# A change to a kernel

A Trainium2 kernel in Tile for eight cores. Each change is traced through the code before it is run; then its result is given, and at the end why.

## The inputs

From the reference program:

~~~python
kernel_name = 'mk_conv_preact_d2_conv_nchw128_cc8285'
~~~

The reference program's inputs, by name, type and shape, before any split over the cores:

~~~text
x: bfloat16 [8, 128, 128, 128]
L0_conv_f: bfloat16 [12]
L1_conv_a1: bfloat16 [1, 128, 64, 2]
L1_conv_b1: bfloat16 [64, 128, 32, 2]
L1_conv_c1: bfloat16 [32, 64, 32, 2]
L1_conv_d1: bfloat16 [32, 64, 1, 2]
L1_conv_a2: bfloat16 [1, 128, 64, 2]
L1_conv_b2: bfloat16 [64, 128, 32, 2]
L1_conv_c2: bfloat16 [32, 64, 32, 2]
L1_conv_d2: bfloat16 [32, 64, 1, 2]
~~~

## The kernel

This version passes the check below.

~~~python
from contextlib import ExitStack
import ml_dtypes
import numpy as np
import concourse.bass as bass
from concourse import mybir
from concourse.kernels.custom_comms.mesh import tile_mesh_alltoall_device
from concourse.libnrt import CoreAddress, get_dma_mask_from_physical, logical_to_physical_core_id
BF = mybir.dt.bfloat16
F32 = mybir.dt.float32
AF = mybir.ActivationFunctionType
ALU = mybir.AluOpType
AX = mybir.AxisListType
GROUPS = [list(range(8))]
WIN = (0, 118, 138)
QWIN = (0, 4, 9, 13)
OCOL = ((0, 59, 0), (59, 118, 0), (118, 128, 49))
def input_shard_spec():
    q = ("core_b", "hbm")
    return {
        "x": (("core_a", "core_b", "hbm"), None, None, None),
        "L1_conv_c1": (None, q, None, None),
        "L1_conv_c2": (None, q, None, None),
    }
def _slot_kx():
    kx = np.zeros(128)
    for s in range(8):
        for t in range(16):
            kx[s * 16 + t] = 16 * s + t if s < 4 else -(16 * (7 - s) + t + 1)
    return kx
def _consts():
    n = np.arange(128)
    w = 2 * np.pi / 128
    parts = {}
    parts["flip"] = np.eye(128)[::-1]
    parts["ident"] = np.eye(128)
    kk = np.arange(65)
    parts["fh"] = np.concatenate([np.cos(w * np.outer(n, kk)), -np.sin(w * np.outer(n, kk[1:64]))], 1)
    ky = np.arange(64)
    c, s = np.cos(w * np.outer(n, ky)), np.sin(w * np.outer(n, ky))
    hv = (slice(0, 32), slice(32, 64))
    parts["mr"] = np.concatenate([m for z in hv for m in (c[:, z], -s[:, z], c[:, z], -s[:, z])], 1)
    parts["mi"] = np.concatenate([m for z in hv for m in (s[:, z], c[:, z], -s[:, z], -c[:, z])], 1)
    kx = _slot_kx()
    hp = n.reshape(4, 4, 8).transpose(1, 0, 2).reshape(-1)
    parts["fc"] = np.cos(w * np.outer(kx, hp))
    parts["fs"] = np.sin(w * np.outer(kx, hp))
    al = np.where(ky == 0, 1.0, 2.0)[:, None] / 16384
    rc, rs = al * np.cos(w * np.outer(ky, n)), -al * np.sin(w * np.outer(ky, n))
    parts["rw"] = np.concatenate([rc, rs], 0)
    parts["g4"] = (n[:, None] // 4 == n[None, :] // 4).astype(float)
    off, o = {}, 0
    for k in parts:
        off[k] = (o, o + parts[k].shape[1])
        o += parts[k].shape[1]
    return np.concatenate(list(parts.values()), 1).astype(ml_dtypes.bfloat16), off
class Evac:
    def __init__(self, nc):
        self.nc, self.a, self.v = nc, 0.0, 0.0
    def pick(self, n):
        ca, cv = 0.833 * n + 60, 1.04 * n + 75
        if self.a + ca <= self.v + cv:
            self.a += ca
            return True
        self.v += cv
        return False
    def copy(self, out, in_, n, scale=None):
        nc = self.nc
        if self.pick(n):
            nc.scalar.activation(out, in_, AF.Copy, scale=1.0 if scale is None else scale)
        elif scale is None:
            nc.vector.tensor_copy(out, in_)
        else:
            nc.vector.tensor_scalar(out, in_, scale, None, op0=ALU.mult)
    def pair(self, moves):
        nc = self.nc
        ca, cv = (sum(r * n + k for _, _, n in moves) for r, k in ((0.833, 60), (1.04, 75)))
        act = self.a + ca <= self.v + cv
        if act:
            self.a += ca
        else:
            self.v += cv
        for out, in_, _ in moves:
            if act:
                nc.scalar.activation(out, in_, AF.Copy)
            else:
                nc.vector.tensor_copy(out, in_)
    def relu(self, out, in_, n, scale):
        nc = self.nc
        if self.pick(n):
            nc.scalar.activation(out, in_, AF.Relu, scale=scale)
        else:
            nc.vector.tensor_scalar(out, in_, 0.0, scale, op0=ALU.max, op1=ALU.mult)
def kernel(tc, ins, outs):
    eng = mybir.EngineType
    with tc.manual_schedule(engines={eng.PE, eng.Activation, eng.DVE, eng.Pool, eng.SP}):
        _body(tc, ins, outs[0])
def _in_turn(items):
    for _, unit in sorted(items, key=lambda it: it[0]):
        unit()
def _body(tc, ins, out):
    nc = tc.nc
    xin = ins["x"]
    c1n, off1 = _consts()
    zeros = nc.inline_tensor(np.zeros((2, 256), ml_dtypes.bfloat16), name="zeros")
    pad = nc.dram_tensor("padded_taps", [520], BF)
    ctab1 = nc.inline_tensor(c1n, name="ctab1")
    x1d = nc.dram_tensor("x1_scratch", [128, 128, 128], BF)
    ev = Evac(nc)
    mm = nc.tensor.matmul
    with ExitStack() as top:
        kp = top.enter_context(tc.sbuf_pool(name="keep", bufs=1))
        big_a = kp.tile([128, 16384], BF, name="big_a")
        big_b = kp.tile([128, 16384], BF, name="big_b")
        big_e = kp.tile([128, 16384], BF, name="big_e")
        cst1 = kp.tile([128, c1n.shape[1]], BF, name="cst1")
        C = {k: cst1[:, a:b] for k, (a, b) in off1.items()}
        ones = kp.tile([128, 1], BF, name="ones")
        ones32 = kp.tile([128, 128], F32, name="ones32")
        epst = kp.tile([128, 1], F32, name="epst")
        gt = kp.tile([128, 2, 16, 64], BF, name="gt")
        bt = kp.tile([128, 16, 2, 128], BF, name="bt")
        ma_r = kp.tile([128, 256], BF, name="ma_r")
        ma_i = kp.tile([128, 256], BF, name="ma_i")
        q2 = kp.tile([128, 128], F32, name="q2")
        r2 = kp.tile([128, 1], F32, name="r2")
        m2 = kp.tile([128, 1], F32, name="m2")
        xv = big_a[:].rearrange("p (c w) -> p c w", c=128)
        a1v = big_b[:].rearrange("p (k c) -> p k c", k=128)
        def wgen(pp, tag, ch, q):
            y0 = 8 * ch
            wc = (big_e if ch % 2 == 0 else big_a)[:].rearrange("p (f r i) -> p f r i", f=128, r=2)
            pss = [pp.tile([128, 2, 256], F32, name="pw", tag=tag, bufs=6) for _ in range(2)]
            for e in range(2):
                for hf in range(2):
                    sl = slice(64 * hf, 64 * hf + 64)
                    mm(pss[hf][:, e, :], bt[sl, q, e, :], gt[sl, :, :, y0 : y0 + 8], start=True, stop=True)
            for hf in range(2):
                i0 = 4 * q + 2 * hf
                ev.copy(wc[:, :, :, i0 : i0 + 2], pss[hf][:].rearrange("p e (r f) -> p f r e", r=2), 512)
        with tc.sbuf_pool(name="pa", bufs=2) as pa, tc.psum_pool(name="pps", bufs=2) as pp:
            ue = pa.tile([128, 394], BF, name="ue", bufs=1)
            uf = pa.tile([128, 266], BF, name="uf", bufs=1)
            tf = pa.tile([128, 118], BF, name="tf", bufs=1)
            def row(q, n0, n, src):
                q.dma_start(out=bass.AP(pad, n0, [[1, n]]), in_=src)
            row(nc.scalar, 254, 12, bass.AP(ins["L0_conv_f"][:].tensor, 0, [[1, 12]]))
            row(nc.scalar, 0, 254, zeros[0, :254])
            row(nc.gpsimd, 266, 254, zeros[1, :254])
            def load_x(g, q):
                q.dma_start(out=xv[:, 8 * g : 8 * g + 8, :], in_=xin[0, 8 * g : 8 * g + 8].rearrange("c h w -> h c w"))
            load_x(0, nc.sync)
            nc.scalar.preload_act_table(AF.Sqrt)
            nc.scalar.dma_start(out=cst1[:], in_=ctab1[:, :])
            load_x(1, nc.sync)
            nc.sync.dma_start(out=uf[:], in_=bass.AP(pad, 0, [[2, 128], [1, 266]]))
            nc.sync.dma_start(out=tf[:], in_=bass.AP(pad, 138, [[1, 128], [1, 118]]))
            for g in range(2, 4):
                load_x(g, nc.sync)
            pid = nc.partition_id()
            for g in range(4, 16):
                load_x(g, nc.sync)
            a_nat = pa.tile([128, 64, 2], BF, name="a_nat", bufs=1)
            b_nat = pa.tile([128, 64, 32, 2], BF, name="b_nat", bufs=1)
            c_nat = pa.tile([32, 16, 32, 2], BF, name="c_nat", bufs=1)
            d_nat = pa.tile([64, 64, 2], BF, name="d_nat", bufs=1)
            def load_w(n, rev):
                nc.sync.dma_start(out=a_nat[:], in_=ins[f"L1_conv_a{n}"][0])
                csrc = ins[f"L1_conv_c{n}"][:]
                if rev:
                    csrc = bass.AP(csrc.tensor, 15 * 64, [[1024, 32], [-64, 16], [2, 32], [1, 2]])
                nc.sync.dma_start(out=c_nat[:], in_=csrc)
                for h in range(2):
                    nc.sync.dma_start(
                        out=d_nat[32 * h : 32 * h + 32], in_=ins[f"L1_conv_d{n}"][:].rearrange("k y u r -> k y (u r)")
                    )
                nc.sync.dma_start(out=b_nat[:], in_=ins[f"L1_conv_b{n}"][:].rearrange("i c j r -> c i j r"))
            with tc.If(pid < 4) as cmp:
                load_w(1, False)
            with cmp.Else():
                load_w(2, True)
            tw = pa.tile([128, 99], BF, name="tw", bufs=1)
            el = pa.tile([128, 128], BF, name="el", bufs=1)
            nc.vector.memset(ones[:], 1.0)
            nc.vector.memset(ones32[:], 1.0)
            nc.vector.memset(epst[:], 1e-5)
            mean = pa.tile([128, 32], F32, name="mean", bufs=1)
            rstd = pa.tile([128, 32], F32, name="rstd", bufs=1)
            def square(g, tag, act=False):
                sq = pa.tile([128, 8, 128], BF, name=tag, bufs=3 if tag == "sq" else 2)
                xg = xv[:, 8 * g : 8 * g + 8, :]
                if act:
                    ev.a += 905
                    nc.scalar.activation(sq[:], xg, AF.Square)
                else:
                    nc.gpsimd.tensor_tensor(sq[:], xg, xg, op=ALU.mult)
                return sq
            sums = pa.tile([128, 2, 128], F32, name="sums", bufs=1)
            def gn1_sums(g, sq):
                ps = pp.tile([128, 512], F32, name="pst", tag="po")
                for j in range(8):
                    mm(ps[:, j : j + 1], xv[:, 8 * g + j, :], ones[:], start=True, stop=True)
                for j in range(8):
                    mm(ps[:, 8 + j : 9 + j], sq[:, j, :], ones[:], start=True, stop=True)
                nc.vector.tensor_copy(
                    sums[:, :, 8 * g : 8 * g + 8], ps[:, :16].rearrange("p (s c) -> p s c", s=2)
                )
            def gn1_steps(g0, n):
                ng, k0 = 2 * n, 2 * g0
                mv, rv = mean[:, k0 : k0 + ng], rstd[:, k0 : k0 + ng]
                t = {}
                def a():
                    pt = pp.tile([128, 2, 8 * n], F32, name="ps_tot", tag="po")
                    mm(pt[:], ones32[:], sums[:, :, 8 * g0 : 8 * (g0 + n)], start=True, stop=True)
                    t["g"] = pa.tile([128, 2, ng], F32, name="gsum")
                    nc.vector.tensor_reduce(
                        t["g"][:], pt[:].rearrange("p s (g k) -> p s g k", k=4), axis=AX.X, op=ALU.add
                    )
                def b():
                    nc.vector.tensor_scalar(mv, t["g"][:, 0, :], 1.0 / 65536, None, op0=ALU.mult)
                def c():
                    t["m"] = pa.tile([128, ng], F32, name="msq")
                    nc.vector.tensor_tensor(t["m"][:], mv, mv, op=ALU.mult)
                def d():
                    t["v"] = pa.tile([128, ng], F32, name="var")
                    nc.vector.scalar_tensor_tensor(
                        t["v"][:], t["g"][:, 1, :], 1.0 / 65536, t["m"][:], op0=ALU.mult, op1=ALU.subtract
                    )
                def e():
                    nc.vector.tensor_scalar(t["v"][:], t["v"][:], 0.0, None, op0=ALU.max)
                def f():
                    nc.scalar.activation(t["v"][:], t["v"][:], AF.Sqrt, bias=epst[:])
                def h():
                    nc.vector.reciprocal(rv, t["v"][:])
                return [a, b, c, d, e, f, h]
            xns = {}
            def center(g, engine):
                xn = xns[g] = pa.tile([128, 8, 128], BF, name="xn")
                if engine is nc.vector:
                    for j in range(2):
                        sl, k = slice(4 * j, 4 * j + 4), 2 * g + j
                        engine.tensor_scalar(
                            xn[:, sl, :],
                            xv[:, 8 * g + 4 * j : 8 * g + 4 * j + 4, :],
                            mean[:, k : k + 1],
                            None,
                            op0=ALU.subtract,
                        )
                    return
                engine.tensor_tensor(
                    xn[:].rearrange("p (a b) w -> p a (b w)", a=2),
                    xv[:, 8 * g : 8 * g + 8, :].rearrange("p (a b) w -> p a (b w)", a=2),
                    mean[:, 2 * g : 2 * g + 2].unsqueeze(2).to_broadcast([128, 2, 512]),
                    op=ALU.subtract,
                )
            sq0 = square(0, "sq", act=True)
            gn1_sums(0, sq0)
            sqs = [square(1, "sq", act=True)]
            uw = pa.tile([128, 3, 128], BF, name="uw", bufs=1)
            pu = pp.tile([128, 512], F32, name="pu", tag="pm", bufs=6)
            pv = pp.tile([128, 512], F32, name="pv", tag="pm", bufs=6)
            for u in range(3):
                mm(pu[:, 128 * u : 128 * u + 128], uf[:, WIN[u] : WIN[u] + 128], C["flip"], start=True, stop=True)
            mm(pv[:, :59], C["flip"], tf[:, 0:118:2], start=True, stop=True)
            for q in range(4):
                c0 = 2 + 32 * q
                mm(pv[:, 59 + 10 * q : 69 + 10 * q], C["flip"], tf[:, c0 : c0 + 20 : 2], start=True, stop=True)
            mm(pv[:, 128:394], C["flip"], uf[:], start=True, stop=True)
            steps = gn1_steps(0, 1)
            steps[0]()
            steps[1]()
            center(0, nc.vector)
            nc.scalar.activation(uw[:].rearrange("p u h -> p (u h)"), pu[:, :384], AF.Copy)
            nc.vector.tensor_copy(tw[:], pv[:, :99])
            pe = pp.tile([128, 512], F32, name="pe", tag="pm", bufs=6)
            for u, (o0, o1, t0) in enumerate(OCOL):
                mm(pe[:, o0:o1], uw[:, u, :], tw[:, t0 : t0 + o1 - o0], start=True, stop=True)
            nc.vector.tensor_copy(ue[:, :266], pv[:, 128:394])
            nc.vector.tensor_scalar(ue[:, 266:394], pe[:, :128], 2.0, None, op0=ALU.mult)
            nc.scalar.activation(el[:], pe[:, :128], AF.Copy, scale=0.02)
            for step in steps[2:]:
                step()
            sqs += [square(g, "sq", act=True) for g in (2, 3)]
            def weight_units():
                units = []
                wt = {}
                def prep():
                    md = wt["md"] = pa.tile([64, 2, 64], BF, name="md", bufs=1)
                    nc.gpsimd.tensor_copy(md[0:32, 0, :], d_nat[0:32, :, 0])
                    nc.gpsimd.tensor_copy(md[0:32, 1, :], d_nat[0:32, :, 1])
                    nc.gpsimd.tensor_copy(md[32:64, 0, :], d_nat[32:64, :, 1])
                    nc.gpsimd.tensor_scalar(md[32:64, 1, :], d_nat[32:64, :, 0], -1.0, None, op0=ALU.mult)
                    sg = wt["sg"] = pa.tile([128, 2], F32, name="sg", bufs=1)
                    nc.gpsimd.memset(sg[:], -1.0)
                    nc.gpsimd.memset(sg[0:32, 0:1], 1.0)
                    sg2 = wt["sg2"] = pa.tile([128, 1], F32, name="sg2", bufs=1)
                    nc.gpsimd.memset(sg2[:], -1.0)
                    nc.gpsimd.memset(sg2[0:64, :], 1.0)
                    cp = wt["cp"] = pa.tile([32, 16, 2, 32], BF, name="cp", bufs=1)
                    nc.gpsimd.tensor_copy(cp[:], c_nat[:].rearrange("j t k r -> j t r k"))
                    ap = wt["ap"] = pa.tile([128, 2, 64], BF, name="ap", bufs=1)
                    nc.gpsimd.tensor_copy(ap[:], a_nat[:].rearrange("o i r -> o r i"))
                    wt["bp"] = pa.tile([128, 16, 2, 2, 64], BF, name="bp", bufs=1)
                    wt["st"] = pa.tile([64, 16, 2, 2, 32], BF, name="st", bufs=1)
                units.append(prep)
                def bperm(h, e, r):
                    def f():
                        nc.gpsimd.tensor_copy(
                            wt["bp"][:, :, e, h, 32 * r : 32 * r + 32],
                            b_nat[:].rearrange("c (q z) j r -> c q z j r", z=4)[:, :, 2 * h + e, :, r],
                        )
                    return f
                units += [bperm(h, e, r) for h in range(2) for e in range(2) for r in range(2)]
                def s_unit(rj, t0):
                    def f():
                        i32 = C["ident"][0:32, 0:32]
                        cp, st = wt["cp"], wt["st"]
                        ps = pp.tile([128, 512], F32, name="ps_s", tag="pm", bufs=6)
                        psv = ps[:64, :256].rearrange("p (t j) -> p t j", t=8)
                        for t in range(8):
                            if rj == 0:
                                mm(psv[:, t, :], cp[:, t0 + t].rearrange("j r k -> j (r k)"), i32, start=True, stop=True)
                            else:
                                mm(psv[0:32, t, :], cp[:, t0 + t, 1, :], i32, start=True, stop=True)
                                mm(psv[32:64, t, :], cp[:, t0 + t, 0, :], i32, start=True, stop=True)
                        ev.copy(
                            st[:, t0 : t0 + 8, :, rj, :],
                            psv.unsqueeze(2).to_broadcast([64, 8, 2, 32]),
                            512,
                            scale=wt["sg"][:64, rj : rj + 1],
                        )
                    return f
                units += [s_unit(rj, t0) for rj in range(2) for t0 in (0, 8)]
                def g_unit(q):
                    def f():
                        ps = pp.tile([128, 512], F32, name="ps_g", tag="pm", bufs=6)
                        for t in range(4):
                            mm(
                                ps[:, 128 * t : 128 * t + 128],
                                wt["st"][:, 4 * q + t].rearrange("p a b j -> p (a b j)"),
                                wt["md"][:].rearrange("p r y -> p (r y)"),
                                start=True,
                                stop=True,
                            )
                        ev.copy(
                            gt[:, :, 4 * q : 4 * q + 4, :].rearrange("p r t y -> p t r y"),
                            ps[:].rearrange("p (t r y) -> p t r y", t=4, r=2),
                            512,
                        )
                    return f
                units += [g_unit(q) for q in range(4)]
                def b_unit(q):
                    def f():
                        ps = pp.tile([128, 512], F32, name="ps_b", tag="pm", bufs=6)
                        for n in range(4):
                            mm(
                                ps[:, 128 * n : 128 * n + 128],
                                wt["bp"][:, q + n // 2, n % 2].rearrange("c h f -> c (h f)"),
                                C["ident"],
                                start=True,
                                stop=True,
                            )
                        ev.copy(bt[:, q : q + 2].rearrange("p a b c -> p (a b c)"), ps[:], 512)
                    return f
                units += [b_unit(q) for q in range(0, 16, 2)]
                def a_unit():
                    ap, sg2 = wt["ap"], wt["sg2"]
                    ps = pp.tile([128, 512], F32, name="ps_a", tag="pm", bufs=6)
                    mm(ps[:, 0:128], ap[:].rearrange("o r i -> o (r i)"), C["ident"], start=True, stop=True)
                    mm(ps[0:64, 128:256], ap[:, 1, :], C["ident"], start=True, stop=True)
                    mm(ps[64:128, 128:256], ap[:, 0, :], C["ident"], start=True, stop=True)
                    ev.copy(ma_r[:, 0:128], ps[:, 0:128], 128, scale=sg2[:])
                    ev.copy(ma_r[:, 128:256], ps[:, 128:256], 128)
                    ev.copy(ma_i[:, 0:128], ps[:, 128:256], 128, scale=-1.0)
                    ev.copy(ma_i[:, 128:256], ps[:, 0:128], 128, scale=sg2[:])
                units.append(a_unit)
                return units
            at, alt, zt, bst, b3t = {}, {}, {}, {}, {}
            def s1(g, j):
                if j == 0:
                    at[g] = pa.tile([128, 8 * 266], BF, name="a")
                    alt[g] = pa.tile([128, 8, 128], BF, name="al", bufs=3)
                ps = pp.tile([128, 394], F32, name="p1", tag="pm", bufs=6)
                mm(ps[:], xns[g][:, j, :], ue[:], start=True, stop=True)
                ev.pair([(at[g][:, 266 * j : 266 * j + 266], ps[:, :266], 266), (alt[g][:, j, :], ps[:, 266:394], 128)])
            def s2(g, i):
                if i == 0:
                    zt[g] = pa.tile([128, 18, 266], BF, name="z")
                    bst[g] = pa.tile([128, 2, 1064], BF, name="bs")
                s = min(118 * i, 2000)
                ps = pp.tile([128, 266], F32, name="py", tag="pm", bufs=6)
                mm(ps[:], at[g][:, s : s + 128], ue[:, :266], start=True, stop=True)
                ev.relu(zt[g][:, i, :], ps[:], 266, 3.96)
            def s3(g, blk, u):
                nb = 354 if blk < 2 else 351
                ps = pp.tile([128, 354], F32, name="pb", tag="pm", bufs=6)
                for k in range(6):
                    i = 6 * blk + k
                    n, t0 = (59, 0) if i < 17 else (56, 3)
                    mm(
                        ps[:, 59 * k : 59 * k + n],
                        zt[g][:, i, WIN[u] : WIN[u] + 128],
                        tw[:, t0 : t0 + n],
                        start=True,
                        stop=True,
                    )
                ev.copy(bst[g][:, u, 354 * blk : 354 * blk + nb], ps[:, :nb], nb)
            def s3r(g):
                b3 = b3t[g] = pa.tile([128, 295], BF, name="b3")
                ps = pp.tile([128, 295], F32, name="pr", tag="pm", bufs=6)
                for k in range(5):
                    for q in range(4):
                        i = QWIN[q] + k
                        n, t0 = (59, 0) if i < 17 else (56, 3)
                        mm(
                            ps[32 * q : 32 * q + 32, 59 * k : 59 * k + n],
                            zt[g][:, i, 234:266],
                            tw[:, t0 : t0 + n],
                            start=True,
                            stop=True,
                        )
                ev.copy(b3[:, :292], ps[:, :292], 292)
            po = {}
            def s4(g, k):
                if k % 4 == 0:
                    po[g] = pp.tile([128, 4, 128], F32, name="po4", tag="po")
                ps = po[g]
                i = k % 4
                mm(ps[:, i, :], alt[g][:, k, :], el[:], start=True, stop=False)
                for u, (o0, o1, t0) in enumerate(OCOL[:2]):
                    mm(
                        ps[:, i, o0:o1],
                        bst[g][:, u, 133 * k : 133 * k + 128],
                        tw[:, t0 : t0 + o1 - o0],
                        start=False,
                        stop=False,
                    )
                q = k // 2
                f0 = 133 * k - 59 * QWIN[q]
                mm(
                    ps[:, i, 118:128],
                    b3t[g][:, f0 : f0 + 128],
                    tw[:, 59 + 10 * q : 69 + 10 * q],
                    start=False,
                    stop=True,
                )
                if i == 3:
                    xs = xv[:, 8 * g + k - 3 : 8 * g + k + 1, :]
                    n = 2 * g + k // 4
                    nc.vector.scalar_tensor_tensor(xs, ps[:], rstd[:, n : n + 1], xs, op0=ALU.mult, op1=ALU.add)
                    ev.v += 607
            def f1(g, j):
                c0 = 8 * g + j
                ps = pp.tile([128, 4, 128], F32, name="pf1", tag="po")
                for i in range(4):
                    mm(ps[:, i, :], xv[:, c0 + i, :], C["fh"], start=True, stop=True)
                ev.copy(a1v[:, :, c0 : c0 + 4], ps[:].rearrange("p c k -> p k c"), 512)
            sq2 = {}
            def post(g):
                nc.sync.dma_start(
                    out=x1d[8 * g : 8 * g + 8].rearrange("c h w -> h c w"), in_=xv[:, 8 * g : 8 * g + 8, :]
                )
                sq2[g] = square(g, "sq2")
            def q2sum(g):
                ps = pp.tile([128, 512], F32, name="pq", tag="po")
                for j in range(8):
                    mm(ps[:, j : j + 1], sq2[g][:, j, :], ones[:], start=True, stop=True)
                nc.vector.tensor_copy(q2[:, 8 * g : 8 * g + 8], ps[:, :8])
                ev.v += 120
            def warm(n):
                pd = pp.tile([128, 512], F32, name="pd", tag="po")
                for _ in range(n):
                    mm(pd[:], C["ident"], cst1[:, :512], start=True, stop=True)
            wu = weight_units()
            gsq = {}
            for tick in range(19):
                it = []
                def put(pos, f, *a):
                    it.append((pos, lambda: f(*a)))
                g = tick
                if g < 16:
                    for j in range(8):
                        put((j + 0.5) / 8, s1, g, j)
                if tick == 0:
                    for k in (1, 2, 3):
                        put(0.1 + 0.1 * k, gn1_sums, k, sqs[k - 1])
                for t0, n, g0, p0, dp in ((0, 3, 1, 0.5, 0.05), (2, 4, 4, 0.31, 0.06), (7, 8, 8, 0.05, 0.1)):
                    if tick == t0:
                        for k, step in enumerate(gn1_steps(g0, n)):
                            put(p0 + dp * k, step)
                if g + 1 < 16:
                    put(0.6 if tick == 0 else 0.52, center, g + 1, nc.gpsimd)
                for pair, t0 in ((4, 0), (6, 1), (8, 2), (10, 3), (12, 4), (14, 5)):
                    for k in range(2):
                        if tick == t0:
                            pos = (0.01, 0.95)[k] if tick == 0 else 0.01 + 0.5 * k
                            act = k == 1 and tick > 0
                            put(pos, lambda g=pair + k, act=act: gsq.__setitem__(g, square(g, "sq", act=act)))
                        if tick == t0 + 1:
                            put(0.08 + 0.13 * k, lambda g=pair + k: gn1_sums(g, gsq[g]))
                g = tick - 1
                if 0 <= g < 16:
                    for i in range(18):
                        put((i + 0.5) / 18, s2, g, i)
                    for u in range(2):
                        put(0.44 + 0.1 * u, s3, g, 0, u)
                        put(0.78 + 0.1 * u, s3, g, 1, u)
                g = tick - 2
                if 0 <= g < 16:
                    for u in range(2):
                        put(0.11 + 0.08 * u, s3, g, 2, u)
                    put(0.07, s3r, g)
                    for k in range(4):
                        put(0.25 + 0.04 * k, s4, g, k)
                        put(0.47 + 0.04 * k, s4, g, 4 + k)
                    put(0.66, f1, g, 0)
                    put(0.87, f1, g, 4)
                    put(0.91, post, g)
                g = tick - 3
                if 0 <= g < 16:
                    put(0.2, q2sum, g)
                if tick == 18:
                    put(0.19, warm, 2)
                if tick >= 17:
                    for k in range(8 if tick == 17 else 4):
                        q = k if tick == 17 else 8 + k
                        put((k + 0.3) / 8, wgen, pp, "pm", 0, q)
                if 5 <= tick < 14 and wu:
                    for k in range(3):
                        if wu:
                            put(0.3 + 0.3 * k, wu.pop(0))
                _in_turn(it)
            pq = pp.tile([128, 512], F32, name="pq2", tag="po")
            mm(pq[:, 0:1], a1v[:, 0, :], ones[:], start=True, stop=True)
            mm(pq[:, 1:2], q2[:], ones32[:, 0:1], start=True, stop=True)
            s2t = pa.tile([128, 2], F32, name="s2t", bufs=1)
            nc.vector.tensor_copy(s2t[:], pq[:, :2])
            ev.v += 1500
            wgen(pp, "pm", 0, 12)
            g4 = pa.tile([128, 128], F32, name="g4", bufs=1)
            nc.vector.tensor_copy(g4[:], C["g4"])
            pt = pp.tile([128, 512], F32, name="pt2", tag="po")
            warm(1)
            mm(pt[:, :2], g4[:], s2t[:], start=True, stop=True)
            wgen(pp, "pm", 0, 13)
            warm(5)
            mv2 = pa.tile([128, 2], F32, name="mv2", bufs=1)
            nc.vector.tensor_scalar(mv2[:], pt[:, :2], 1.0 / 65536, None, op0=ALU.mult)
            v2 = pa.tile([128, 1], F32, name="v2", bufs=1)
            nc.vector.tensor_tensor(v2[:], mv2[:, 0:1], mv2[:, 0:1], op=ALU.mult)
            nc.vector.tensor_tensor(v2[:], mv2[:, 1:2], v2[:], op=ALU.subtract)
            nc.vector.tensor_scalar(v2[:], v2[:], 0.0, None, op0=ALU.max)
            nc.scalar.activation(v2[:], v2[:], AF.Sqrt, bias=epst[:])
            nc.vector.reciprocal(r2[:], v2[:])
            nc.vector.tensor_scalar(m2[:], mv2[:, 0:1], -16384.0, None, op0=ALU.mult)
        pb = top.enter_context(tc.sbuf_pool(name="pb", bufs=2, reuse_waits="tile"))
        big_c = pb.tile([128, 16384], BF, name="big_c", bufs=1)
        big_d = pb.tile([128, 16384], BF, name="big_d", bufs=1)
        xf = big_c[:].rearrange("p (z l f) -> p z l f", z=2, l=128)
        with tc.psum_pool(name="pbp", bufs=2, reuse_waits="tile") as pp:
            def f2(z, i):
                ks = [0] if i < 0 else list(range(4 * i + 1, 4 * i + 5))
                ps = pp.tile([128, 4, 128], F32, name="pf2", tag="pw", bufs=6)
                cols = slice(128 * z, 128 * z + 128)
                for j, k in enumerate(ks):
                    edge = k in (0, 64)
                    mm(ps[:, j, :], a1v[:, k, :], C["mr"][:, cols], start=True, stop=edge)
                    if not edge:
                        mm(ps[:, j, :], a1v[:, 64 + k, :], C["mi"][:, cols], start=False, stop=True)
                if i < 0:
                    nc.vector.tensor_scalar(xf[:, z, 0, :], ps[:, 0, 0:64], r2[:], None, op0=ALU.mult)
                    if z == 0:
                        nc.vector.tensor_scalar(
                            xf[:, 0, 0, 0:1], ps[:, 0, 0:1], m2[:], r2[:], op0=ALU.add, op1=ALU.mult
                        )
                    return
                k0 = 4 * i + 1
                l0 = (7 - (4 * i) // 16) * 16 + (4 * i) % 16
                if i < 15:
                    pos = xf[:, z, k0 : k0 + 4, :]
                    both = bass.AP(pos.tensor, pos.offset, [pos.ap[0], [64 * (l0 - k0), 2], *pos.ap[1:]])
                    ev.copy(both, ps[:].rearrange("p k (s f) -> p s k f", s=2), 512, scale=r2[:])
                else:
                    nc.vector.tensor_scalar(xf[:, z, k0 : k0 + 3, :], ps[:, :3, 0:64], r2[:], None, op0=ALU.mult)
                    nc.vector.tensor_scalar(xf[:, z, l0 : l0 + 4, :], ps[:, :, 64:128], r2[:], None, op0=ALU.mult)
            for z in range(2):
                for i in range(-1, 16):
                    f2(z, i)
                    if z == 0 and i in (2, 6):
                        wgen(pp, "pw", 0, 14 + (i == 6))
                    if z == 1 and i % 2:
                        wgen(pp, "pw", 1, (i + 1) // 2)
                half = slice(8192 * z, 8192 * z + 8192)
                tile_mesh_alltoall_device(
                    tc,
                    big_d[:, half].rearrange("p (s f) -> p s f", s=8),
                    big_c[:, half].rearrange("p (s f) -> p s f", s=8),
                    replica_groups=GROUPS,
                )
            xr = big_d[:].rearrange("p (z b t r y) -> p z t y r b", z=2, b=8, t=16, r=2)
            osend = big_b[:].rearrange("p (h o r y) -> p h o r y", h=8, o=128, r=2)
            pts = {}
            def mix(ch, y2):
                wc = (big_e if ch % 2 == 0 else big_a)[:].rearrange("p (f m) -> p f m", f=128)
                if y2 == 0:
                    pts[ch] = pb.tile([128, 8, 2, 8, 16], BF, name="pt", bufs=3)
                ps = pp.tile([128, 512], F32, name="pmx", tag="px" if ch < 7 else "pw", bufs=2 if ch < 7 else 6)
                for n in range(32):
                    t, y = n // 2, 2 * y2 + n % 2
                    mm(
                        ps[:, 16 * n : 16 * n + 16],
                        wc[:, t * 8 + y],
                        xr[:, ch // 4, t, 8 * (ch % 4) + y],
                        start=True,
                        stop=True,
                    )
                ev.copy(
                    pts[ch][:, 2 * y2 : 2 * y2 + 2].rearrange("p y r b t -> p y (r b) t"),
                    ps[:].rearrange("p (t y m) -> p y m t", t=16, y=2),
                    512,
                )
            def astage(ch, y2):
                ps = pp.tile([128, 2, 256], F32, name="pa2", tag="px" if ch < 7 else "pw", bufs=2 if ch < 7 else 6)
                for e in range(2):
                    for ri, ma in ((0, ma_r), (1, ma_i)):
                        mm(
                            ps[:, e, :],
                            pts[ch][:, 2 * y2 + e, ri].rearrange("p b t -> p (b t)"),
                            ma[:],
                            start=ri == 0,
                            stop=ri == 1,
                        )
                ev.copy(osend[:, ch, :, :, 2 * y2 : 2 * y2 + 2], ps[:].rearrange("p e (r o) -> p o r e", r=2), 512)
            def exchange(ch, cuts=(0, 2048)):
                src = big_b[:, 2048 * ch : 2048 * ch + 2048]
                dst = big_b[:, 2048 * ((ch - 1) % 8) :][:, :2048]
                parts = [slice(a, b) for a, b in zip(cuts, cuts[1:])]
                with tc.collective(replica_groups=GROUPS, shared_outs=[dst], sems=len(parts)) as cc:
                    incs = [
                        cc.remote_dma_broadcast_einops(
                            dst[:, sl],
                            src[:, sl],
                            remote_sem=sem,
                            rearrange="R (S p) f -> S (R p) f",
                            sizes={"p": 16},
                        )
                        for sl, sem in zip(parts, cc.sems)
                    ]
                    for sl, sem, inc in zip(parts, cc.sems, incs):
                        cc.wait_inc(sem, inc, acquire=[dst[:, sl]])
                return dst.rearrange("p (o r y) -> p o r y", o=128, r=2)
            orv = big_c[:].rearrange("p (o f) -> p o f", o=128)
            ory = big_c[:].rearrange("p (o r y) -> p o r y", o=128, r=2)
            sx0 = bt[:].rearrange("p a b c -> p (a b c)").rearrange("p (o f) -> p o f", o=32)
            sx0y = bt[:].rearrange("p a b c -> p (a b c)").rearrange("p (o r y) -> p o r y", o=32, r=2)
            for ch in range(8):
                it = []
                for y2 in range(4):
                    it.append(((y2 + 0.4) / 4, lambda y2=y2: mix(ch, y2)))
                    if y2 < 3:
                        it.append(((y2 + 1.5) / 4, lambda y2=y2: astage(ch, y2)))
                if ch > 0:
                    it.append((0.05, lambda: astage(ch - 1, 3)))
                if ch < 7:
                    qs = range(16) if ch else range(9, 16)
                    for n, q in enumerate(qs):
                        it.append(((n + 0.5) / len(qs), lambda q=q: wgen(pp, "pw", ch + 1, q)))
                _in_turn(it)
                if ch == 7:
                    tail = [(6, exchange(6))]
                    astage(7, 3)
                    tail.append((7, exchange(7, (0, 512, 2048))))
                    for n, part in tail:
                        ys = slice(8 * n, 8 * n + 8)
                        nc.vector.tensor_copy(ory[:, :32, :, ys], part[:, :32])
                        nc.scalar.activation(sx0y[:, :, 0, ys], part[:, :32, 1], AF.Copy, scale=-1.0)
                        nc.scalar.activation(sx0y[:, :, 1, ys], part[:, :32, 0], AF.Copy)
                        nc.gpsimd.tensor_copy(ory[:, 64:, :, ys], part[:, 64:])
                    for n, part in tail:
                        nc.vector.tensor_copy(ory[:, 32:64, :, 8 * n : 8 * n + 8], part[:, 32:64])
                elif ch:
                    part = exchange(ch - 1)
                    nc.gpsimd.tensor_copy(ory[:, :, :, 8 * ch - 8 : 8 * ch], part)
                if ch == 6:
                    nc.gpsimd.tensor_scalar(sx0y[:, :, 0, :48], ory[:, :32, 1, :48], -1.0, None, op0=ALU.mult)
                    nc.gpsimd.tensor_copy(sx0y[:, :, 1, :48], ory[:, :32, 0, :48])
                if ch in (3, 6):
                    dst = big_d if ch == 3 else big_e
                    for e in range(2):
                        q = 2 * (ch == 6) + e
                        for hq in range(4):
                            nc.sync.dma_start(
                                out=dst[32 * hq : 32 * hq + 32, 4096 * e : 4096 * e + 4096],
                                in_=x1d[32 * q : 32 * q + 32, 32 * hq : 32 * hq + 32, :].rearrange("o h w -> o (h w)"),
                            )
        xres = [t[:, :8192].rearrange("p (q h w) -> p q h w", q=2, h=32) for t in (big_d, big_e)]
        with tc.psum_pool(name="pcp", bufs=2, reuse_waits="tile") as pp:
            ress = {}
            warm = pp.tile([128, 256], F32, name="warm", bufs=1)
            for _ in range(24):
                mm(warm[:], C["ident"], cst1[:, :256], start=True, stop=True)
            pieces = [(0, 0, 1), (0, 1, 1), (0, 2, 2)] + [(q, z, 2) for q in (1, 2, 3) for z in (0, 2)]
            def piece(p):
                q, z, nz = pieces[p]
                base = 8192 * (q % 2)
                v = big_a[:, base : base + 4096].rearrange("p (z h o) -> p z h o", z=4, h=32)
                sx = sx0 if q == 0 else big_a[:, base + 4096 : base + 8192].rearrange("p (o f) -> p o f", o=32)
                oq = orv[:, 32 * q : 32 * q + 32, :]
                n = 32 * nz
                hs = slice(32 * z, 32 * z + n)
                no = 512 // n
                for o0 in range(0, 32, no):
                    if z == 0 and q:
                        os = slice(o0, o0 + no)
                        nc.vector.tensor_scalar(sx[:, os, 0:64], oq[:, os, 64:128], -1.0, None, op0=ALU.mult)
                        nc.vector.tensor_copy(sx[:, os, 64:128], oq[:, os, 0:64])
                    ps = pp.tile([128, no, n], F32, name="pk", bufs=4)
                    for j in range(no):
                        mm(ps[:, j, :], oq[:, o0 + j, :], C["fc"][:, hs], start=True, stop=False)
                        mm(ps[:, j, :], sx[:, o0 + j, :], C["fs"][:, hs], start=False, stop=True)
                    ev.copy(
                        v[:, z : z + nz, :, o0 : o0 + no].rearrange("p z h o -> p (z h) o"),
                        ps[:].rearrange("p o h -> p h o"),
                        512,
                    )
                res = ress[p] = pb.tile([128, 8 * nz, 128], BF, name="res", tag="pt", bufs=3)
                for s in range(2 * nz):
                    ps = pp.tile([128, 4, 128], F32, name="pz", bufs=3)
                    h = 8 * z + 4 * s
                    act = s % 2 == 1
                    if act:
                        mm(ps[:], C["ident"], xres[q // 2][:, q % 2, h : h + 4, :], start=True, stop=False)
                    for j in range(4):
                        for hq in range(4):
                            mm(
                                ps[32 * hq : 32 * hq + 32, j, :],
                                v[:, (h + j) // 8, 8 * hq + (h + j) % 8, :],
                                C["rw"],
                                start=not act,
                                stop=not act or j == 3,
                            )
                    dst = res[:, 4 * s : 4 * s + 4, :]
                    if act:
                        nc.scalar.activation(dst, ps[:], AF.Copy)
                    else:
                        nc.vector.tensor_tensor(dst, ps[:], xres[q // 2][:, q % 2, h : h + 4, :], op=ALU.add)
            def own(p):
                store(p, 0, ress[p][:].rearrange("p h w -> p (h w)"))
            def store(p, b, src):
                q, z, nz = pieces[p]
                dst = out[b, 32 * q : 32 * q + 32].rearrange("o (a h) w -> a o (h w)", a=4)
                nc.sync.dma_start(out=dst[:, :, 1024 * z : 1024 * (z + nz)], in_=src)
            def buffers(p):
                f = 1024 * pieces[p][2]
                if p < 2:
                    near, far = big_e[:, 8192 + 3072 * p :], big_d[:, 8192 + 4096 * p :]
                elif p % 2 == 0:
                    near, far = big_b[:, :8192], big_b[:, 8192:]
                else:
                    near, far = big_e[:, 8192:], big_d[:, 8192:]
                near, far = near[:, : 3 * f], far[:, : 4 * f]
                def slot(b):
                    return near[:, (b - 1) * f : b * f] if b < 4 else far[:, (b - 4) * f : (b - 3) * f]
                return near, far, slot
            sems = {}
            def gather(ps, stream):
                slots = [buffers(p) for p in ps]
                outs = [t for near, far, _ in slots for t in (near, far)]
                with tc.collective(replica_groups=GROUPS, shared_outs=outs, sems=len(outs), stream=stream) as cc:
                    for n, p in enumerate(ps):
                        sems[p] = cc, cc.sems[2 * n], cc.sems[2 * n + 1]
                    for arm in tc.SwitchCoreId([mybir.EngineType.Pool], n=128):
                        rank = arm.logical % 8
                        if not rank:
                            cc.wait_entry_barrier(synchronizes=outs)
                            continue
                        d = logical_to_physical_core_id(arm.logical - rank, arm.node_id_4)
                        ca = CoreAddress.from_physical(d)
                        for p, (_, _, slot) in zip(ps, slots):
                            cc.remote_dma(
                                slot(rank),
                                ress[p][:].rearrange("p h w -> p (h w)"),
                                remote_sem=sems[p][1 + rank // 4],
                                pid=ca.pnc,
                                routing_id=ca.rid,
                                dma_engine_mask=get_dma_mask_from_physical(arm.pa.phys, d),
                            )
            def finish(p, mine=()):
                near, far, slot = buffers(p)
                cc, snear, sfar = sems[p]
                cc.wait_inc(snear, 48, acquire=[near])
                for b in range(1, 4):
                    store(p, b, slot(b))
                for m in mine:
                    own(m)
                cc.wait_inc(sfar, 32, acquire=[far])
                for b in range(4, 8):
                    store(p, b, slot(b))
            for p in range(3):
                piece(p)
            with tc.If(pid == 0):
                own(0)
            gather((0, 1, 2), 0)
            piece(3)
            with tc.If(pid == 0):
                finish(0, (1,))
                finish(1)
                own(2)
            for p in range(3, len(pieces)):
                gather((p,), p % 2)
                if p + 1 < len(pieces):
                    piece(p + 1)
                last = p + 1 == len(pieces)
                with tc.If(pid == 0):
                    finish(p - 1)
                    if not last:
                        own(p)
            with tc.If(pid == 0):
                finish(p, (p,))
~~~

## The check

Each version is built for the chip and then run in the instruction-level simulator with its race detector on. The run must end, and the outputs must be finite and agree with the reference within bounds. A version can fail by a data race, a semaphore race, a deadlock, NaN or inf, wrong values, a read of memory that it has not written, or a refusal by the build. The simulator fills memory that was never written with NaN and refuses most reads of bytes that still belong to an earlier tile. Tile gives a tile its slot at its first write; tiles of one tag take their slots in the order in which the code first writes them, while other ready work may be reordered; a deadlock over slots is found when the kernel is built. The race detector takes semaphore waits and drains, with what follows from them, as order. Queue order serves between TensorE's matmuls and transposes, except in the row-tile case below; on another engine it does not order a compute instruction's write after an earlier compute instruction's read, whatever the distance. It also counts as data races, when nothing orders them, two engines on one PSUM bank and 32-partition quadrant, reads included; two matmuls from different row tiles of one tiling mode into one bank and quadrant; and two Pool instructions in which different Q7 cores both read or both write the same 16 partitions, the cores being counted from each operand's start partition. A wait on an engine's compute instruction covers its earlier compute instructions. Most reads of SBUF or PSUM bytes last written under another tensor's name are refused, padding included.

## Change 1, to the kernel above

~~~diff
--- before.py
+++ after.py
@@ -255,26 +255,26 @@
             sq0 = square(0, "sq", act=True)
             gn1_sums(0, sq0)
             sqs = [square(1, "sq", act=True)]
+            steps = gn1_steps(0, 1)
+            steps[0]()
+            steps[1]()
+            center(0, nc.vector)
             uw = pa.tile([128, 3, 128], BF, name="uw", bufs=1)
             pu = pp.tile([128, 512], F32, name="pu", tag="pm", bufs=6)
             pv = pp.tile([128, 512], F32, name="pv", tag="pm", bufs=6)
-            for u in range(3):
-                mm(pu[:, 128 * u : 128 * u + 128], uf[:, WIN[u] : WIN[u] + 128], C["flip"], start=True, stop=True)
             mm(pv[:, :59], C["flip"], tf[:, 0:118:2], start=True, stop=True)
             for q in range(4):
                 c0 = 2 + 32 * q
                 mm(pv[:, 59 + 10 * q : 69 + 10 * q], C["flip"], tf[:, c0 : c0 + 20 : 2], start=True, stop=True)
             mm(pv[:, 128:394], C["flip"], uf[:], start=True, stop=True)
-            steps = gn1_steps(0, 1)
-            steps[0]()
-            steps[1]()
-            center(0, nc.vector)
+            for u in range(3):
+                mm(pu[:, 128 * u : 128 * u + 128], uf[:, WIN[u] : WIN[u] + 128], C["flip"], start=True, stop=True)
+            nc.vector.tensor_copy(tw[:], pv[:, :99])
+            nc.vector.tensor_copy(ue[:, :266], pv[:, 128:394])
             nc.scalar.activation(uw[:].rearrange("p u h -> p (u h)"), pu[:, :384], AF.Copy)
-            nc.vector.tensor_copy(tw[:], pv[:, :99])
             pe = pp.tile([128, 512], F32, name="pe", tag="pm", bufs=6)
             for u, (o0, o1, t0) in enumerate(OCOL):
                 mm(pe[:, o0:o1], uw[:, u, :], tw[:, t0 : t0 + o1 - o0], start=True, stop=True)
-            nc.vector.tensor_copy(ue[:, :266], pv[:, 128:394])
             nc.vector.tensor_scalar(ue[:, 266:394], pe[:, :128], 2.0, None, op0=ALU.mult)
             nc.scalar.activation(el[:], pe[:, :128], AF.Copy, scale=0.02)
             for step in steps[2:]:
@@ -488,7 +488,7 @@
                         for k, step in enumerate(gn1_steps(g0, n)):
                             put(p0 + dp * k, step)
                 if g + 1 < 16:
-                    put(0.6 if tick == 0 else 0.52, center, g + 1, nc.gpsimd)
+                    put(0.6 if tick == 0 else 0.005, center, g + 1, nc.gpsimd)
                 for pair, t0 in ((4, 0), (6, 1), (8, 2), (10, 3), (12, 4), (14, 5)):
                     for k in range(2):
                         if tick == t0:
~~~

### Trace

1. The hunks in order.
 - Startup hunk: `gn1_steps(0, 1)`, `steps[0]()`, `steps[1]()` and `center(0, nc.vector)` move ahead of the tap matmuls. This touches `sums`, `mean`, `xn` and one `po` bank.
 - Same hunk: the `pv` matmuls now precede the `pu` matmuls. Both are tag `pm`, one bank each.
 - Same hunk: the copies to `tw` and `ue[:, :266]` move ahead of the `uw` activation, the one to `ue[:, :266]` also ahead of `pe`.
 - Loop hunk: `center(g + 1, nc.gpsimd)` goes from position 0.52 to 0.005 for every tick but 0. It touches `xn` (two slots), `mean` and the order inside a tick.

2. Startup: is `mean[:, 0:2]` written before `center(0, nc.vector)` reads it? `gn1_sums(0, sq0)` stands above and fills `sums[:, :, 0:8]`. `steps[0]` reduces to `t["g"]` and `steps[1]` writes `mv`, which is `mean[:, 0:2]`. The center follows, with j = 0 and 1 reading columns 0 and 1. The remaining steps, `steps[2:]`, still run afterwards on the same dictionary, so `rstd[:, 0:2]` is still produced.

3. Startup: who writes what `pe` reads? It reads `uw`, written by the activation from `pu[:, :384]`, and `tw`, copied from `pv[:, :99]`. Both lines stand above the `pe` matmuls. `pv` columns 0 to 98 come from the 59-column matmul and four 10-column ones; columns 128 to 393 come from the `uf` matmul. The copies to `tw` and `ue` follow all of them. `ue[:, 266:394]` is still written after `pe`, and its first reader is `s1` in tick 0.

4. Startup slots: tag `pm` has six slots and `po` two, eight banks in all. The first writes are now `pv`, `pu`, `pe`: three of six `pm` slots, with no earlier holder. On `po`, `pst` for group 0 is followed by `ps_tot`, the same sequence as before. Swapping `pv` and `pu` therefore starves nothing. Each is 512 fp32, a whole 2 KiB bank, so a VectorE read of `pv` beside matmuls into `pu` meets different banks.

5. Loop: does `xn` with two slots still rotate? In tick g the center writes `xn` for g + 1, needing the slot of g - 1. Its readers are `s1(g - 1, 0..7)`, all in tick g - 1, the last at 7.5/8. At tick 1, center(2) takes the slot of group 0, read in tick 0. At tick 14, center(15) takes the slot of group 13, read in tick 13. Every release lies earlier in the order, so no cycle forms.

6. Loop: is `mean` for group g + 1 written before position 0.005 of tick g? The writers are `b` in `gn1_steps`, with `mv` = `mean[:, 2*g0 : 2*g0 + 2*n]`.
 - Tick 0, groups 1 to 3: `b` at 0.5 + 0.05 = 0.55. center(1) stays at 0.6, and center(2) and center(3) come in ticks 1 and 2. Covered.
 - Tick 2, groups 4 to 7: `b` at 0.31 + 0.06 = 0.37. center(4) is in tick 3. Covered.
 - Tick 7, groups 8 to 15: `a` at 0.05, `b` at 0.15. center(8) is in tick 7, because g + 1 = 8 there.

7. Follow tick 7. `_in_turn` sorts by position, so center(8) at 0.005 runs before `a` at 0.05 and `b` at 0.15. At 0.52 it came after both. The Pool branch reads `mean[:, 2 * g : 2 * g + 2]` with g = 8, columns 16 and 17. Writes so far cover 0:2, 2:8 and 8:16. `mean` has `bufs=1` and no memset, so columns 16 and 17 have no writer at that point. Dependencies are taken from the traced order: the later `b` becomes a write after this read, not its producer, so no wait can repair it.

8. What do those bytes hold? `pa` opens directly after `keep`, and `mean` is allocated once in it, so no earlier tile supplies data there. The bytes are unwritten, filled with NaN by the simulator. The Pool subtract would then make all of `xns[8]` NaN for `s1(8, j)` in tick 8. Center(9) to center(15) run from tick 8 on, after `b`, and are covered.

9. Ranking: the startup hunk closes everywhere. The loop hunk brings one certain fault on every schedule, the Pool read of `mean[:, 16:18]` in tick 7 ahead of its only writer. NaN in `xn` and the outputs is its consequence and comes later. The forecast is a read of memory that was never written.

Verdict before the run: it reads memory that it has not written, or goes out of bounds (chance of passing: 3 in 100).

### Result

The version read memory that it had not written, or went out of bounds.

~~~text
concourse.bass_interp.WorkerFailure: Worker process crashed during simulation: 1 (exit code 1), 2 (exit code 1), 3 (exit code 1), 4 (exit code 1), 5 (exit code 1), 6 (exit code 1), 7 (exit code 1), 8 (exit code 1)
Worker 1 raised RuntimeError: Attempt to read data for sbuf tensor mean_172 (id: 29) accessed memory that's uninitialized
(The other workers' errors are in this exception's `raised`, and on stderr.)
~~~

## Trying a fix

Steps 6 and 7 already found this fault. The message's `mean_172` is the tile `mean`, refused as uninitialized; its unwritten part is columns 16 and 17, read by center(8) at 0.005 of tick 7, ahead of step `b` at 0.15. A repair has to put that one center after `b`.

~~~diff
--- before.py
+++ after.py
@@ -489,5 +489,5 @@
                             put(p0 + dp * k, step)
                 if g + 1 < 16:
-                    put(0.6 if tick == 0 else 0.005, center, g + 1, nc.gpsimd)
+                    put({0: 0.6, 7: 0.52}.get(tick, 0.005), center, g + 1, nc.gpsimd)
                 for pair, t0 in ((4, 0), (6, 1), (8, 2), (10, 3), (12, 4), (14, 5)):
                     for k in range(2):
~~~

Tick 7 regains position 0.52, after `b` at 0.15, so columns 16 and 17 have their writer; groups 4 to 7 are written in tick 2 and groups 9 to 15 are centered from tick 8 on. The other ticks but 0 keep the early center, whose `xn` slot was last read in the previous tick. `g` still equals the tick at this line. The remaining risk is a second fault in the startup order or in Pool's order that the first message hid. Chance of passing: 93 in 100.

The patched version passed the check.

The run confirms that center(8) at 0.52 of tick 7, behind `b` at 0.15, reads written columns; the patched version was not run on a chip. It cures the fault and gives up the early center in tick 7 alone. Moving the entry `(7, 8, 8, 0.05, 0.1)` into tick 6, behind `gn1_sums` at 0.21, might keep it; that is untried. "its unwritten part is columns 16 and 17" is false: columns 16 to 31 were unwritten, and 16 and 17 are those that were read.

## Why change 1 failed

The deciding rule, that memory never written may as a rule not be read, comes from the check; the order comes from the code. Tile takes a read's producer from what is traced before it. Before the change, center(8) at 0.52 sorted behind its producer. A chip would be harmed (not run): by program order the subtract takes whatever those SBUF bytes held, so group 8 would be centred by a wrong mean.

The trace in hindsight. The forecast was right, and steps 6 and 7 decided it. In step 5 the slot for center(15) is that of group 13, read in tick 13, which agrees with two `xn` slots. The result settles that the read itself is refused, so the NaN of step 8 never reaches an output. The startup reordering, closed in steps 2 to 4, stands in the patched version too, which passed.

To carry over. When a position in a sorted per-tick schedule is moved earlier, check every tick in which the moved unit's producer is queued in that same tick, and compare the two positions there.
